# A change to a kernel

A Trainium2 kernel in raw Bass. Each change is traced through the code before it is run; then its result is given, and at the end why.

## The inputs

From the reference program:

~~~python
kernel_name = 'mk_gnn_preln_d2_gnn_r32_1e99b1'
~~~

The reference program's inputs, by name, type and shape:

~~~text
x: float32 [50000, 128]
src: int32 [25000]
dst: int32 [25000]
L0_gnn_W0: float32 [128, 128]
L0_gnn_b0: float32 [128]
L0_gnn_cw0: float32 [4]
L0_gnn_cb0: float32 [1]
L0_gnn_a0: float32 [1]
L0_gnn_g0: float32 [128]
L0_gnn_be0: float32 [128]
L0_gnn_blank0: float32 [128]
L0_gnn_W1: float32 [128, 128]
L0_gnn_b1: float32 [128]
L0_gnn_cw1: float32 [4]
L0_gnn_cb1: float32 [1]
L0_gnn_a1: float32 [1]
L0_gnn_g1: float32 [128]
L0_gnn_be1: float32 [128]
L0_gnn_blank1: float32 [128]
L1_gnn_W_msg: float32 [128, 128]
L1_gnn_b_msg: float32 [128]
L1_gnn_W_ih: float32 [384, 128]
L1_gnn_W_hh: float32 [384, 128]
L1_gnn_b_ih: float32 [384]
L1_gnn_b_hh: float32 [384]
~~~

## The kernel

This version passes the check below. Parts that the changes do not touch are left out, as marked.

~~~python
from contextlib import ExitStack
import concourse.bass as bass
from concourse import mybir
F32 = mybir.dt.float32
BF16 = mybir.dt.bfloat16
I32 = mybir.dt.int32
ALU = mybir.AluOpType
ACT = mybir.ActivationFunctionType
AX = mybir.AxisListType
P = 128
N, D, E = 50000, 128, 25000
LO, HI = 128, 392
NPAD = LO * HI
EC = 196
EPAD = P * EC
EREM = E - (P - 1) * EC
RT = 8
NCH = NPAD // (P * RT)
LASTP = (N - (NCH - 1) * P * RT) // RT
EQ = EC // NCH
JG = 14
NG = EC // JG
CW = 512
# ... lines 24 to 30 left out
class Steps:
    def __init__(self, eng, sem):
        self.eng, self.sem, self.base, self.n = eng, sem, 0, 0
    def mark(self, ins):
        ins.then_inc(self.sem, 1)
        self.n += 1
    def here(self):
        return self.base + self.n
    def wait(self):
        self.eng.wait_ge(self.sem, self.here())
# ... lines 41 to 51 left out
def chunk_loop(eng, body, n=NCH, steps=None, per=0, peel=2):
    for i in range(peel):
        body(i, i % 2, i // 2)
    def both(k):
        body(2 * k + peel, 0, k + peel // 2)
        body(2 * k + peel + 1, 1, k + peel // 2)
    engine_loop(eng, (n - peel) // 2, both, steps, 2 * per)
    if n % 2:
        body(n - 1, 0, n // 2)
def two_halves(eng, first, second, half=EPAD // CW, tail=0):
    for c in range(3):
        first(c, c % 2, c // 2)
    def a(k):
        first(2 * k + 3, 1, k + 1)
        first(2 * k + 4, 0, k + 2)
# ... lines 67 to 72 left out
    for c in range(2 * half - tail, 2 * half):
        second(c, c % 2, c // 2)
def behind(par, use, lag):
    return (par - lag) % 2, use - (lag + 1 - par) // 2
# ... lines 77 to 83 stand in the diff
    def pb(name, shape, dt=F32, c=ctx):
        return c.enter_context(nc.psum_tensor(name, shape, dt))
    def sem(name):
        return ctx.enter_context(nc.semaphore(name))
# ... lines 88 to 96 left out
    with ctx:
        ident = sb("ident", [P, P])
        identb = sb("identb", [P, P], BF16)
# ... lines 100 to 104 left out
        iota_w = sb("iota_w", [P, HI])
# ... lines 106 to 118 left out
        node_pos = sb("node_pos", [P, HI], I32)
# ... lines 120 to 133 left out
        with c1:
            iw_i = sb("iw_i", [P, HI], I32, c1)
# ... lines 136 to 147 left out
            def _(sp):
                sp.wait_ge(s_ms, 2)
                m = (P - 1) * EC
                for t, s, o in ((edge_src, src, 0), (edge_dst, dst, 1)):
# ... lines 152 to 157 left out
                loads.append(sp.dma_start(edge_dst[1:P, 0:1], dst[0:m].rearrange("(p j) -> p j", j=EC)[:, EC - 1:EC],
                                          allow_slow_non_contiguous=True))
                for i in range(2):
                    W, b, cw, cb, a, g, be, bl = conv[i]
# ... lines 162 to 165 left out
                for ins in loads:
                    ins.then_inc(s_ld, 16)
            NLOAD = 9 + 16
            @block.gpsimd
            def _(pool):
                nc.gpsimd.memset(edge_src[:], NPAD).then_inc(s_ms, 1)
                nc.gpsimd.memset(edge_dst[:], -1).then_inc(s_ms, 1)
                nc.gpsimd.iota(iw_i[:], [[1, HI]], base=0, channel_multiplier=0).then_inc(s_io, 1)
                nc.gpsimd.iota(ip_i[:], [[1, 1]], base=0, channel_multiplier=1).then_inc(s_io, 1)
            @block.vector
            def _(dve):
# ... lines 177 to 180 left out
                st.mark(nc.vector.tensor_copy(iota_w[:], iw_i[:]))
                st.mark(nc.vector.tensor_copy(iota_p[:], ip_i[:]))
                st.wait()
                st.mark(nc.vector.tensor_scalar(ident[:], iota_w[:, 0:P], iota_p[:, 0:1], None, ALU.is_equal))
                st.mark(nc.vector.tensor_scalar(identb[:], iota_w[:, 0:P], iota_p[:, 0:1], None, ALU.is_equal))
                st.mark(nc.vector.tensor_scalar(later[:], iota_w[:, 0:P], iota_p[:, 0:1], None, ALU.is_gt))
                st.mark(nc.vector.tensor_scalar(row0[:], ones[:], iota_p[:, 0:1], 0.0, ALU.mult, ALU.is_equal))
                st.mark(nc.vector.tensor_scalar(ones_last[:], ones[:], iota_p[:, 0:1], float(LASTP),
                                                ALU.mult, ALU.is_lt))
                dve.wait_ge(s_ld, 16 * NLOAD)
                for i in range(2):
                    st.mark(nc.vector.tensor_scalar(blw[i][:], ones[:], blc[i][:, 0:1], None, ALU.mult))
                st.mark(nc.vector.tensor_copy(dstf[:], edge_dst[:]))
                for at, e in ((src_at, edge_src[:, 0:EC]), (dst_at, edge_dst[:, 1:EC + 1])):
# ... lines 195 to 201 left out
                    st.mark(nc.vector.tensor_scalar(tmpf[:], tmpf[:], float(HI), None, ALU.mult))
# ... lines 203 to 208 left out
                st.mark(nc.vector.tensor_tensor(same1[:], dstf[:, 1:EC + 3], dstf[:, 2:EC + 4], ALU.is_equal))
                st.mark(nc.vector.tensor_tensor(same2[:], dstf[:, 1:EC + 1], dstf[:, 3:EC + 3], ALU.is_equal))
                st.mark(nc.vector.tensor_tensor(tmpf[:], dstf[:, 1:EC + 1], dstf[:, 0:EC], ALU.is_equal))
# ... lines 212 to 215 left out
                st.mark(nc.vector.scalar_tensor_tensor(put_idx[:], tmpf[:], float(FAR), dstf[:, 1:EC + 1],
                                                       ALU.mult, ALU.add))
# ... lines 218 to 221 left out
                for i in range(2):
                    st.mark(nc.vector.tensor_scalar(blank_o[i][:], blank_p[i][:], cwb[i][:, 0:1], cbb[i][:, 0:1],
                                                    ALU.mult, ALU.add))
                for m in range(1, 4):
                    st.wait()
                    for i in range(2):
                        st.mark(nc.vector.scalar_tensor_tensor(blank_o[i][:], blank_p[i][:], cwb[i][:, m:m + 1],
                                                               blank_o[i][:], ALU.mult, ALU.add))
# ... lines 230 to 233 left out
                st.wait()
            @block.tensor
            def _(pe):
# ... lines 237 to 242 stand in the diff
        s_pad = sem("s2_pad")
        s_stat = sem("s2_stat")
        s_root = sem("s2_root")
        s_cols = sem("s2_cols")
        s_rows = sem("s2_rows")
        s_hout = [sem("s2_h0"), sem("s2_h1")]
# ... lines 249 to 254 stand in the diff
        s_cnt = sem("s2_cnt")
        s_run = sem("s2_run")
        s_look = sem("s2_look")
        s_red = sem("s2_red")
        cnt_lo = sb("cnt_lo", [P, 2, HI])
        c2 = ExitStack()
        with c2:
            xb = [sb(f"xb{i}", [P, RT, D], F32, c2) for i in range(2)]
            hb = [sb(f"hb{i}", [P, RT, D], F32, c2) for i in range(2)]
            stats = sb("stats", [P, RT, 6], F32, c2)
            mv = sb("mv", [P, 2, RT, 2], F32, c2)
            root = sb("root", [P, 2, RT], F32, c2)
            cols = sb("ln_cols", [P, 2, 2, RT], F32, c2)
            allsrc = sb("allsrc", [P, EPAD], I32, c2)
            srcf = sb("srcf", [P, EC], F32, c2)
# ... lines 270 to 289 stand in the diff
                sp.dma_start(allsrc[:, 0:E], src.partition_broadcast(P)).then_inc(s_all, 16)
                xf = x[0:(NCH - 1) * P * RT, :].rearrange("(c p t) f -> c p t f", p=P, t=RT)
                of = [o_tab[i].rearrange("(c p t) f -> c p (t f)", p=P, t=RT) for i in range(2)]
                def load(i, par, use):
                    sp.wait_ge(s_xfree[par], use + 1)
                    sp.dma_start(xb[par][:], xf[bass.ds(i, 1)].rearrange("c p t f -> (c p) t f")
                                 ).then_inc(s_xin[par], 16)
                    for q in range(2):
                        sp.dma_start(of[q][bass.ds(i, 1)].rearrange("c p n -> (c p) n"), filled[q][:]
                                     ).then_inc(s_fill, 16)
                chunk_loop(sp, load, NCH - 1)
# ... lines 301 to 304 left out
                for q in range(2):
                    sp.dma_start(of[q][NCH - 1], filled[q][:]).then_inc(s_fill, 16)
                sp.wait_ge(s_fill, 16 * 2 * NCH)
# ... lines 308 to 313 stand in the diff
            def _(dve):
                st = Steps(dve, s_dv2)
                ev = allsrc[:, :].rearrange("p (q j) -> p q j", j=EC)
                st.mark(nc.vector.memset(cnt_lo[:, 0], 0.0))
                st.mark(nc.vector.tensor_copy(srcf[:], edge_src[:, 0:EC]))
                st.mark(nc.vector.tensor_scalar(tmpi[:], edge_src[:, 0:EC], LO - 1, None, ALU.bitwise_and))
                st.wait()
                st.mark(nc.vector.tensor_copy(lof[:], tmpi[:]))
                st.wait()
                st.mark(nc.vector.tensor_scalar(tmpi[:], edge_src[:, 0:EC], 7, None, ALU.logical_shift_right))
                st.wait()
# ... lines 325 to 370 stand in the diff
                    st.mark(nc.vector.reciprocal(cols[:, par, 0, :], root[:, par, :]))
                    st.wait()
                    st.mark(nc.vector.scalar_tensor_tensor(cols[:, par, 1, :], mv[:, par, :, 0], -1.0,
                                                           cols[:, par, 0, :], ALU.mult, ALU.mult))
                    st.wait()
                    dve.sem_inc(s_cols, 1)
                chunk_loop(dve, chunk, NCH, st, DV)
                reduce(NCH - 1, 0)
                st.wait()
                st.mark(nc.vector.tensor_tensor(occ[:], within[:], before[:], ALU.add))
# ... lines 381 to 392 stand in the diff
                    nc.tensor.matmul(psL[q][:], hotT[:, q % 2, :], cnt_lo[:, q % 2, :], start=True, stop=True
                                     ).then_inc(s_look, 1)
                def chunk(i, par, use):
                    for q in range(EQ):
                        column(EQ * i + q, q, par, isinstance(i, int) and i == q == 0)
                chunk_loop(pe, chunk)
            @block.scalar
            def _(act):
# ... lines 401 to 403 left out
                def chunk(i, par, use):
                    def column(q):
                        j = EQ * i + q
                        act.wait_ge(s_hotT, j + 1)
                        nc.scalar.activation(hotT[:, q % 2, :], psT[:], ACT.Copy).then_inc(s_hotc, 1)
                        act.wait_ge(s_cnt, j + 1)
                        nc.scalar.activation(cnt_lo[:, (q + 1) % 2, :], psC[:], ACT.Copy).then_inc(s_run, 1)
                    column(0)
                    column(1)
                    act.wait_ge(s_stat, i + 1)
                    nc.scalar.activation(root[:, par], mv[:, par, :, 1], ACT.Sqrt, bias=epsc[:, 0:1]
                                         ).then_inc(s_root, 1)
                    column(2)
                    column(3)
                    act.wait_ge(s_cols, i + 1)
                    need(act, s_hout[par], 16 * use)
                    for t in range(RT):
                        nc.scalar.activation(hb[par][:, t, :], xb[par][:, t, :], ACT.Relu,
                                             bias=cols[:, par, 1, t:t + 1], scale=cols[:, par, 0, t:t + 1]
                                             ).then_inc(s_rows, 1)
                    act.wait_ge(s_rows, RT * (i + 1))
                    act.sem_inc(s_xfree[par], 1)
                    act.dma_start(hf[bass.ds(i, 1)].rearrange("c p n -> (c p) n"),
                                  hb[par][:].rearrange("p t f -> p (t f)")).then_inc(s_hout[par], 16)
# ... lines 428 to 433 stand in the diff
        node_look = sb("node_look", [P, HI, 2], I32)
        pay0 = sb("pay0", [P, EC, 2], I32)
        c3 = ExitStack()
        with c3:
            has = sb("has", [P, HI], F32, c3)
            ones_w = sb("ones_w", [P, HI], F32, c3)
            upto_hi = sb("upto_hi", [P, 2, HI], F32, c3)
            rank = sb("rank", [P, 2, HI], F32, c3)
            late = sb("late", [P, HI], F32, c3)
            ps = [pb(f"ps3_{i}", [P, HI], F32, c3) for i in range(4)]
            block = c3.enter_context(nc.Block())
            @block.vector
            def _(dve):
# ... lines 447 to 451 left out
                st.mark(nc.vector.tensor_scalar(late[:], iota_w[:], float(LO), iota_p[:, 0:1], ALU.mult, ALU.add))
                st.wait()
                dve.wait_ge(s_pe3, 4)
                for q in range(2):
                    st.mark(nc.vector.tensor_tensor_scan(upto_hi[:, q], ones_w[:], ps[2 * q][:], 0.0,
                                                         ALU.mult, ALU.add))
# ... lines 458 to 464 left out
                st.mark(nc.vector.tensor_scalar(late[:], late[:], upto_hi[:, 1, HI - 1:HI], None, ALU.add))
# ... lines 466 to 468 left out
                st.mark(nc.vector.tensor_tensor(rank[:, 1], rank[:, 1], has[:], ALU.mult))
# ... lines 470 to 472 left out
                st.mark(nc.vector.tensor_scalar(late[:], rank[:, 1], float(EPAD), float(-NPAD), ALU.is_ge, ALU.mult))
# ... lines 474 to 489 left out
            def _(sp):
                sp.wait_ge(s_dv3, 5)
                sp.dma_start(sort_tab.rearrange("(p j) w -> p j w", j=EC), pay0[:]).then_inc(s_out3, 16)
# ... lines 493 to 498 stand in the diff
            s_tk = sem(name + "_tk")
            ib = sb(name + "_ib", [P, 2, JG], I32, cbuf)
            rb = sb(name + "_rb", [P, 2, JG, 2], I32, cbuf)
            st = Steps(pool, s_cp)
            def group(i, par, use):
# ... lines 504 to 506 left out
                st.mark(nc.gpsimd.tensor_copy(ib[:, par], idx[:, bass.ds(JG * i, JG)]))
                if scatter:
                    st.mark(nc.gpsimd.tensor_copy(rb[:, par], cols[:, bass.ds(JG * i, JG), :]))
# ... lines 510 to 512 left out
            def take(i, par):
                st.mark(nc.gpsimd.tensor_copy(cols[:, bass.ds(JG * i, JG), :], rb[:, par]))
# ... lines 515 to 540 left out
        def convolve(layer):
# ... lines 542 to 554 left out
            with c:
# ... lines 556 to 569 left out
                def _(pool):
# ... lines 571 to 575 left out
                    def gather(i, par):
                        pool.wait_ge(s_done, i + 1)
                        pool.wait_ge(s_halo, i + 1)
                        st.mark(nc.gpsimd.tensor_copy(gi[:, par], gat_src[:, bass.ds(JG * i + 3, JG)]))
# ... lines 580 to 585 left out
                    def scatter(i, par, use):
                        need(pool, s_sc[par], 16 * JG * use)
                        st.mark(nc.gpsimd.tensor_copy(pi[:, par], put_idx[:, bass.ds(JG * i, JG)]))
# ... lines 589 to 600 left out
                    chunk_loop(pool, group, NG, st, 2)
# ... lines 602 to 605 left out
                def _(act):
                    act.sem_inc(s_halo, 2)
                    bl = blank_p[layer][:].unsqueeze(1)
                    def group(i, par, use):
# ... lines 610 to 613 left out
                        nc.scalar.activation(ms1[:, par], same1[:, bass.ds(JG * i, JG + 2)], ACT.Copy
                                             ).then_inc(s_fb, 1)
                        nc.scalar.activation(ms2[:, par], same2[:, bass.ds(JG * i, JG)], ACT.Copy).then_inc(s_fb, 1)
# ... lines 617 to 621 left out
                    chunk_loop(act, group, NG)
                @block.vector
                def _(dve):
# ... lines 625 to 629 left out
                    def group(i, par, use):
# ... lines 631 to 644 left out
                        need(dve, s_sc[par], 16 * JG * use)
# ... lines 646 to 657 left out
                        st.mark(nc.vector.tensor_scalar(ob[par][:], ob[par][:], cw[:, 0:1], cb[:, 0:1],
                                                        ALU.mult, ALU.add))
                        for q, v in enumerate((lo14, A[:], H2[par][:])):
                            st.wait()
                            st.mark(nc.vector.scalar_tensor_tensor(ob[par][:], v, cw[:, q + 1:q + 2], ob[par][:],
                                                                   ALU.mult, ALU.add))
# ... lines 664 to 668 left out
                    chunk_loop(dve, group, NG, st, group_marks)
        def statistics(layer, pool_work=None):
# ... lines 671 to 679 left out
            with c:
# ... lines 681 to 692 left out
                def _(sp):
                    def load(i, par, use):
                        sp.wait_ge(s_fr[par], use + 1)
                        for t, v in ((hb, hv), (ob, ov)):
                            sp.dma_start(t[par][:], v[bass.ds(i, 1)].rearrange("c p n -> (c p) n")
                                         ).then_inc(s_in[par], 16)
                    chunk_loop(sp, load)
# ... lines 700 to 704 left out
                def _(dve):
                    st = Steps(dve, s_dv)
                    def chunk(i, par, use):
                        dve.wait_ge(s_in[par], 32 * (use + 1))
                        nc.vector.scalar_tensor_tensor(ob[par][:], hb[par][:], ab[layer][:, 0:1], ob[par][:],
                                                       ALU.mult, ALU.add).then_inc(s_u, 1)
                    chunk_loop(dve, chunk)
# ... lines 712 to 716 left out
                    st.mark(nc.vector.tensor_scalar(tot[:], tot[:], 1.0 / N, None, ALU.mult))
                    st.wait()
                    st.mark(nc.vector.tensor_tensor(var[:], tot[:, 0, :], tot[:, 0, :], ALU.mult))
# ... lines 720 to 727 left out
                    st.mark(nc.vector.tensor_tensor(bn_s[layer][:], rt[:], gb[layer][:], ALU.mult))
                    st.wait()
                    st.mark(nc.vector.tensor_tensor(var[:], tot[:, 0, :], bn_s[layer][:], ALU.mult))
# ... lines 731 to 734 left out
                def _(act):
                    def chunk(i, par, use):
                        act.wait_ge(s_u, i + 1)
                        act.wait_ge(s_fr[par], use + 1)
                        nc.scalar.activation(sq[par][:], ob[par][:], ACT.Square).then_inc(s_q, 1)
                    chunk_loop(act, chunk)
# ... lines 741 to 743 left out
                def _(pe):
                    for par in range(2):
                        pe.sem_inc(s_fr[par], 1)
                    def chunk(i, par, use):
                        first, last = (isinstance(i, int) and i == v for v in (0, NCH - 1))
                        w = ones_last if last else ones
                        for t, s, ps in ((ob, s_u, psU), (sq, s_q, psQ)):
                            pe.wait_ge(s, i + 1)
                            for q in range(2):
                                ins = nc.tensor.matmul(ps[:], w[:], t[par][:, 512 * q:512 * (q + 1)],
                                                       start=first and q == 0, stop=last and q == 1,
                                                       skip_group_check=True)
                        ins.then_inc(s_pe, 1)
                        pe.wait_ge(s_pe, i + 1)
                        pe.sem_inc(s_fr[par], 1)
                    chunk_loop(pe, chunk)
        bn_s = [sb(f"bn_s{i}", [P, D]) for i in range(2)]
        bn_t = [sb(f"bn_t{i}", [P, D]) for i in range(2)]
        def apply0(pool_work):
# ... lines 763 to 767 left out
            with c:
# ... lines 769 to 773 left out
                def _(sp):
                    def load(i, par, use):
                        need(sp, s_out[par], 16 * use)
                        for t, v in ((hb, hv), (ob, ov)):
                            sp.dma_start(t[par][:], v[bass.ds(i, 1)].rearrange("c p t f -> (c p) t f")
                                         ).then_inc(s_in[par], 16)
                    chunk_loop(sp, load)
# ... lines 781 to 784 left out
                def _(act):
                    def store(i, par, use):
                        act.wait_ge(s_r, i + 1)
                        act.dma_start(wv[bass.ds(i, 1)].rearrange("c p t f -> (c p) t f"), ob[par][:]
                                      ).then_inc(s_out[par], 16)
                    chunk_loop(act, store)
# ... lines 791 to 793 left out
                def _(dve):
# ... lines 795 to 797 left out
                    def chunk(i, par, use):
                        dve.wait_ge(s_in[par], 32 * (use + 1))
                        normalise(nc, st, hb[par], ob[par][:], ab[0], sc, sh)
                        st.wait()
                        dve.sem_inc(s_r, 1)
                    chunk_loop(dve, chunk, NCH, st, 4)
        def apply1():
# ... lines 805 to 813 left out
            with c:
# ... lines 815 to 827 left out
                def _(sp):
                    def load(i, par, use):
                        last = isinstance(i, int) and i == NCH - 1
                        sp.wait_ge(s_free, i + 1)
                        for t, v in ((hb, hv), (ob, ov)) + (() if last else ((xb, xv),)):
                            sp.dma_start(t[par][:], v[bass.ds(i, 1)].rearrange("c p t f -> (c p) t f")
# ... lines 834 to 839 left out
                    chunk_loop(sp, load)
                @block.vector
                def _(dve):
# ... lines 843 to 845 left out
                    st.mark(nc.vector.tensor_scalar(number[:], iota_w[:, 0:RT], float(P), iota_p[:, 0:1],
                                                    ALU.mult, ALU.add))
# ... lines 848 to 851 left out
                    def chunk(i, par, use):
                        last = isinstance(i, int) and i == NCH - 1
                        dve.wait_ge(s_in[par], 48 * (use + 1) + (16 if last else 0))
                        need(dve, s_out[par], 16 * RT * use)
                        st.mark(nc.vector.tensor_copy(rb[par][:, :, D].bitcast(I32), number[:]))
                        normalise(nc, st, hb[par], ob[par][:], ab[1], sc, sh)
                        st.mark(nc.vector.tensor_scalar(number[:], number[:], float(P * RT), None, ALU.add))
                        st.wait()
                        st.mark(nc.vector.tensor_tensor(rb[par][:, :, 0:D], ob[par][:], xb[par][:], ALU.add))
                        st.wait()
                        dve.sem_inc(s_r, 1)
                        dve.sem_inc(s_free, 1)
                    chunk_loop(dve, chunk, NCH, st, 7)
                @block.gpsimd
                def _(pool):
                    st = Steps(pool, s_cp)
                    def chunk(i, par, use):
                        if isinstance(i, int) and i == NCH - 1:
                            pool.wait_ge(s_free, NCH - 2 + 1)
                            nc.gpsimd.memset(xb[0][:], 0.0).then_inc(s_pad, 1)
                        need(pool, s_out[par], 16 * RT * use)
                        st.mark(nc.gpsimd.tensor_copy(pi[:, par], node_pos[:, bass.ds(RT * i, RT)]))
                        st.wait()
                        pool.wait_ge(s_r, i + 1)
                        pool.sem_inc(s_tk, 1)
                        for t in range(RT):
                            pool.indirect_dma_start(x2_tab, bass.IndirectOffsetOnAxis(ap=pi[:, par, t:t + 1], axis=0),
                                                    rb[par][:, t, :], None).then_inc(s_out[par], 16)
                    chunk_loop(pool, chunk, NCH, st, 1)
# ... lines 881 to 888 stand in the diff
            pf = sb("pf", [P, EC], F32, c4)
            pi4 = sb("pi4", [P, EC], I32, c4)
            pj4 = sb("pj4", [P, EC], I32, c4)
# ... lines 892 to 895 left out
            def _(dve):
                st = Steps(dve, s_dv4)
                def do(ins):
                    st.mark(ins)
# ... lines 900 to 907 left out
                do(nc.vector.scalar_tensor_tensor(pf[:], pg[:], float(EC), ph[:], ALU.mult, ALU.add))
                do(nc.vector.tensor_copy(pg[:], edge_src[:, 0:EC]))
                do(nc.vector.tensor_scalar(pg[:], pg[:], float(NPAD), None, ALU.is_ge))
                do(nc.vector.scalar_tensor_tensor(sort_at[:], pg[:], float(FAR), pf[:], ALU.mult, ALU.add))
                do(nc.vector.tensor_copy(pair[:, :, 0], pair[:, :, 1]))
# ... lines 913 to 919 stand in the diff
        wmsg = sb("wmsg", [P, D])
        bmsg = sb("bmsg", [P, D])
        bih = sb("bih", [P, 3])
# ... lines 923 to 932 left out
        TPC = CW // P
# ... lines 934 to 951 left out
        with c5:
# ... lines 953 to 961 left out
            psT = [pb(f"i_psT{i}", [P, TPC, P], F32, c5) for i in range(2)]
# ... lines 963 to 966 left out
            def _(sp):
# ... lines 968 to 972 left out
                for ins in loads:
                    ins.then_inc(s_w, 16)
                def chunk(i, par, use):
                    need(sp, s_relu, TPC * (i - 1))
                    sp.dma_start(xb[par][:], x2v[bass.ds(i, 1)].rearrange("c p t w -> (c p) t w")
                                 ).then_inc(s_xin[par], 16)
                    if not isinstance(i, int) or i >= 2:
                        store_h(i - 2, par)
                    if not isinstance(i, int) or i >= 3:
                        store_m(i - 3, 1 - par)
                def store_h(i, par):
                    sp.wait_ge(s_hT, i + 1)
                    sp.dma_start(htv[:, bass.ds(i, 1), :].rearrange("f c n -> f (c n)"), hT[par][:]
                                 ).then_inc(s_hst[par], 16)
                def store_m(i, par):
                    sp.wait_ge(s_me, i + 1)
                    sp.dma_start(msgv[0][bass.ds(i, 1)].rearrange("c p n -> (c p) n"),
                                 mb[par][:].rearrange("p t f -> p (t f)")).then_inc(s_mst[par], 16)
                chunk_loop(sp, chunk, NPC, peel=4)
# ... lines 992 to 1003 left out
            def _(dve):
                st = Steps(dve, s_dv)
                def do(ins):
                    st.mark(ins)
# ... lines 1008 to 1017 left out
                def evacuate(i, par, use):
                    dve.wait_ge(s_pm, i + 1)
                    need(dve, s_mst[par], 16 * use)
                    nc.vector.tensor_tensor(mb[par][:], psM[par][:], bmsg[:].unsqueeze(1).to_broadcast([P, TPC, D]),
                                            ALU.add).then_inc(s_me, 1)
                def chunk(i, par, use):
                    dve.wait_ge(s_xin[par], 16 * (use + 1))
                    for t in range(TPC):
                        st.mark(nc.vector.bn_stats(stats[:, t, :], xb[par][:, t, 0:D]))
                    st.wait()
                    dve.sem_inc(s_tk, 1)
                    for t in range(TPC):
                        st.mark(nc.vector.bn_aggr(mv[:, par, t, :], stats[:, t, :]))
                    st.wait()
                    dve.sem_inc(s_stat, 1)
                    if not isinstance(i, int) or i >= 2:
                        evacuate(i - 2, *behind(par, use, 2))
                    dve.wait_ge(s_root, i + 1)
                    st.mark(nc.vector.reciprocal(cols[:, par, 0, :], root[:, par, :]))
                    st.wait()
                    st.mark(nc.vector.scalar_tensor_tensor(cols[:, par, 1, :], mv[:, par, :, 0], -1.0,
                                                           cols[:, par, 0, :], ALU.mult, ALU.mult))
                    st.wait()
                    dve.sem_inc(s_cols, 1)
                chunk_loop(dve, chunk, NPC, st, 2 * TPC + 2)
# ... lines 1043 to 1045 left out
            def _(act):
                def copy_state(i, par, use):
                    act.wait_ge(s_tr, TPC * (i + 1))
                    need(act, s_hst[par], 16 * use)
                    need(act, s_pm, i - 1)
                    nc.scalar.activation(hT[par][:].rearrange("f (p t) -> f t p", t=TPC), psT[par][:], ACT.Copy
                                         ).then_inc(s_hT, 1)
                def chunk(i, par, use):
                    act.wait_ge(s_stat, i + 1)
                    nc.scalar.activation(root[:, par], mv[:, par, :, 1], ACT.Sqrt, bias=epsc[:, 0:1]
                                         ).then_inc(s_root, 1)
                    if not isinstance(i, int) or i >= 1:
                        copy_state(i - 1, *behind(par, use, 1))
                    act.wait_ge(s_cols, i + 1)
                    need(act, s_tr, TPC * (i - 1))
                    for t in range(TPC):
                        nc.scalar.activation(rb[par][:, t, :], xb[par][:, t, 0:D], ACT.Relu,
                                             bias=cols[:, par, 1, t:t + 1], scale=cols[:, par, 0, t:t + 1]
                                             ).then_inc(s_relu, 1)
                chunk_loop(act, chunk, NPC)
                copy_state(NPC - 1, 1, NPC // 2 - 1)
            @block.tensor
            def _(pe):
# ... lines 1069 to 1071 left out
                def messages(i, par, use):
                    pe.wait_ge(s_hT, i + 1)
                    need(pe, s_me, i - 1)
                    for t in range(TPC):
                        ins = nc.tensor.matmul(psM[par][:, t, :], hT[par][:, t:CW:TPC], wmsg[:], start=True, stop=True)
                    ins.then_inc(s_pm, 1)
                def chunk(i, par, use):
                    pe.wait_ge(s_relu, TPC * (i + 1))
                    need(pe, s_hT, i - 1)
                    for t in range(TPC):
                        nc.tensor.transpose(psT[par][:, t, :], rb[par][:, t, :], ident[:]).then_inc(s_tr, 1)
                    if not isinstance(i, int) or i >= 1:
# ... lines 1084 to 1089 stand in the diff
        s_g = [sem("r_g0"), sem("r_g1")]
        s_ib = sem("r_ib")
        s_clr = sem("r_clear")
        s_hn, s_pr, s_pz, s_pi = sem("r_hn"), sem("r_pr"), sem("r_pz"), sem("r_pi")
# ... lines 1094 to 1103 left out
        with c6:
# ... lines 1105 to 1132 left out
            def _(sp):
                def step(s, src_m, dst_m, last):
                    done = NPC * s
                    def load(c, par):
                        sp.dma_start(hin[par][:], htv[:, bass.ds(c, 1), :].rearrange("f c n -> f (c n)")
                                     ).then_inc(s_hin[par], 16)
                    def store_m(c, par):
                        sp.wait_ge(s_me, done + c + 2)
                        sp.dma_start(msgv[dst_m][bass.ds(c, 1)].rearrange("c p n -> (c p) n"),
                                     mb[par][:].rearrange("p t f -> p (t f)")).then_inc(s_mst[par], 16)
                    def load_x2(c, par, use):
                        need(sp, s_fin[par], 16 * TPC * use)
                        sp.dma_start(x2b[par][:], x2v[bass.ds(c, 1)].rearrange("c p t w -> (c p) t w")
                                     ).then_inc(s_x2[par], 16)
                    def chunk(c, par, use):
                        sp.wait_ge(s_d1, done + c + 1)
                        sp.sem_inc(s_tk, 1)
                        if not isinstance(c, int) or c < NPC - 2:
                            load(c + 2, par)
                        if not last:
                            sp.wait_ge(s_h, done + c + 3)
                            sp.dma_start(htv[:, bass.ds(c, 1), :].rearrange("f c n -> f (c n)"), hnew[par][:]
                                         ).then_inc(s_hst[par], 16)
                        if not isinstance(c, int) or c >= 1:
                            if not last:
                                store_m(c - 1, 1 - par)
                            elif not isinstance(c, int) or c < NPC - 1:
                                load_x2(c + 1, *behind(par, use, -1))
# ... lines 1161 to 1165 left out
                    two_halves(sp, chunk, chunk, tail=2)
# ... lines 1167 to 1173 left out
            def _(pool):
# ... lines 1175 to 1177 left out
                def step(s, src_m, dst_m, last):
# ... lines 1179 to 1187 left out
                    def gather(c, par):
                        pool.wait_ge(s_sel, TQ * (HALF * s + c + 1))
                        pool.sem_inc(s_tk, 1)
                        nc.gpsimd.tensor_copy(ib[:, par], srow[:, bass.ds(TQ * c, TQ)]).then_inc(s_ib, 1)
# ... lines 1192 to 1197 left out
                    def clear(c):
                        pool.wait_ge(s_pi, HALF * s + c - HALF + 1)
                        pool.sem_inc(s_tk, 1)
                        nc.gpsimd.tensor_copy(agg[:, bass.ds(CW * (c - HALF), CW)], zero[:]).then_inc(s_clr, 1)
                    def first(c, par, use):
# ... lines 1203 to 1210 left out
                    two_halves(pool, first, second)
# ... lines 1212 to 1218 left out
            def _(pe):
                def step(s, src_m, dst_m, last):
                    done = NPC * s
                    def finish(c, par):
                        pe.wait_ge(s_h, done + c + 3)
                        pe.wait_ge(s_me, done + c + 1)
                        for t in range(TPC):
                            if last:
                                ins = nc.tensor.transpose(psM[:, t, :], hnew[par][:, t:CW:TPC], ident[:])
                            else:
                                ins = nc.tensor.matmul(psM[:, t, :], hnew[par][:, t:CW:TPC], wmsg[:],
                                                       start=True, stop=True)
                        ins.then_inc(s_pm, 1)
                    def gates(c, par, use, edges):
# ... lines 1233 to 1236 left out
                        for g, ps, free, sig in ((0, psR, s_r, s_pr), (1, psZ, s_z, s_pz)):
                            pe.wait_ge(free, done + c + 1)
                            ins = nc.tensor.matmul(ps[:], whh[:, g * D:(g + 1) * D], hin[par][:], start=True,
                                                   stop=not edges)
                            if edges:
                                ins = nc.tensor.matmul(ps[:], wih[:, g * D:(g + 1) * D],
                                                       agg[:, bass.ds(CW * (c - HALF), CW)], start=False, stop=True)
                            ins.then_inc(sig, 1)
                        if edges:
                            pe.wait_ge(s_t2, HALF * s + c - HALF + 1)
                            nc.tensor.matmul(psI[:], wih[:, 2 * D:3 * D], agg[:, bass.ds(CW * (c - HALF), CW)],
# ... lines 1248 to 1255 left out
                    def first(c, par, use):
# ... lines 1257 to 1265 left out
                    two_halves(pe, first, second)
# ... lines 1267 to 1269 left out
            def _(act):
                act.sem_inc(s_r, 1)
                act.sem_inc(s_z, 1)
                def step(s, src_m, dst_m, last):
                    done = NPC * s
                    def select(c):
                        act.wait_ge(s_sb, HALF * s + c)
                        for q in range(TQ):
                            nc.scalar.activation(dist[:, q, :], iota_w[:, 0:SW], ACT.Abs,
                                                 bias=lrank[:, bass.ds(TQ * c + q, 1)]).then_inc(s_di, 1)
                        act.wait_ge(s_di, TQ * (HALF * s + c + 1))
                        act.wait_ge(s_sel, TQ * (HALF * s + c + 2))
                        nc.scalar.activation(sel[:], dist[:], ACT.Relu, bias=1.0, scale=-1.0).then_inc(s_sb, 1)
                    def chunk(c, par, edges):
                        if not edges:
                            select(c)
                        act.wait_ge(s_pr, done + c + 1)
                        nc.scalar.activation(rs[par][:], psR[:], ACT.Sigmoid, bias=brz[:, 0:1]).then_inc(s_r, 1)
                        act.wait_ge(s_pz, done + c + 1)
                        act.wait_ge(s_d2, done + c)
                        nc.scalar.activation(zs[par][:], psZ[:], ACT.Sigmoid, bias=brz[:, 1:2]).then_inc(s_z, 1)
                        act.wait_ge(s_h, done + c + 1)
                        if edges:
                            act.wait_ge(s_t2, HALF * s + c - HALF + 2)
                        else:
                            act.wait_ge(s_t1, done + c + 3)
                        nc.scalar.activation(ns[par][:], ts[par][:], ACT.Tanh, bias=bih[:, 2:3]).then_inc(s_n, 1)
                    two_halves(act, lambda c, par, use: chunk(c, par, False), lambda c, par, use: chunk(c, par, True))
                steps(act, step)
            @block.vector
            def _(dve):
# ... lines 1301 to 1308 left out
                def step(s, src_m, dst_m, last):
                    done = NPC * s
                    chunks = HALF * s
                    def ranks(c):
                        _, at = nc.values_load_multi_w_load_instructions(
                            base[0:1, bass.ds(TQ * c, TQ)], [mybir.EngineType.DVE], min_val=0, max_val=E,
                            skip_runtime_bounds_check_because="ranks of sources, counted in stage 3, are within 0 .. E")
                        return at
                    def add(c, q, at):
# ... lines 1318 to 1320 left out
                        nc.vector.tensor_tensor(agg[:, bass.ds(at[q], SW)], psS[q // 2][:, q % 2, 0:SW],
                                                agg[:, bass.ds(at[q], SW)], ALU.add).then_inc(s_ev, 1)
                    def evacuate(c, par, use):
                        dve.wait_ge(s_pm, done + c + 1)
                        if last:
                            dve.wait_ge(s_x2[par], 16 * (use + 1))
                            need(dve, s_fin[par], 16 * TPC * use)
# ... lines 1328 to 1332 left out
                    def hidden(c, par, edges):
                        dve.wait_ge(s_hn, done + c + 1)
                        dve.wait_ge(s_r, done + c + 2)
                        nc.vector.scalar_tensor_tensor(ts[par][:], psHN[par][:], bhh[:, 2:3], rs[par][:],
                                                       ALU.add, ALU.mult).then_inc(s_t1, 1)
# ... lines 1338 to 1341 left out
                    def update(c, par, use, between=()):
# ... lines 1343 to 1350 left out
                        nc.vector.tensor_tensor(dsb[:], dsb[:], zs[par][:], ALU.mult).then_inc(s_d2, 1)
# ... lines 1352 to 1357 left out
                    def first(c, par, use):
# ... lines 1359 to 1381 left out
                    two_halves(dve, first, second)
# ... lines 1383 to 1394 left out
_CONV = ["W", "b", "cw", "cb", "a", "g", "be", "blank"]
_GRU = ["W_msg", "b_msg", "W_ih", "W_hh", "b_ih", "b_hh"]
def kernel(**inputs):
# ... lines 1398 to 1408 left out
    x, src, dst = given("x"), given("src"), given("dst")
    conv = [[given(f"L0_gnn_{p}{i}", p == "W") for p in _CONV] for i in range(2)]
    gru = [given(f"L1_gnn_{p}", p.startswith("W_")) for p in _GRU]
# ... lines 1412 to 1415 left out
~~~

## The check

Each version is built for the chip and then run in the instruction-level simulator with its race detector on. The run must end, and the outputs must be finite and agree with the reference within bounds. A version can fail by a data race, a semaphore race, a deadlock, NaN or inf, wrong values, a read of memory that it has not written, or a refusal by the build. The simulator fills memory that was never written with NaN and refuses most reads of bytes that still belong to an earlier tile.

## Change 1, to the kernel above

~~~diff
--- before.py
+++ after.py
@@ -77,7 +77,7 @@
 def need(eng, sem, value):
     if not (isinstance(value, int) and value <= 0):
         eng.wait_ge(sem, value)
-def build(nc, x, src, dst, conv, gru, out):
+def build(nc, x, src, dst, conv, gru, out, upto=99):
     ctx = ExitStack()
     def sb(name, shape, dt=F32, c=ctx):
         return c.enter_context(nc.sbuf_tensor(name, shape, dt))
@@ -237,6 +237,8 @@
                 pe.wait_ge(s_dv, 11)
                 for i in range(2):
                     nc.tensor.matmul(pbl[i][:], blw[i][:], wt[i][:], start=True, stop=True).then_inc(s_pe, 1)
+        if upto <= 1:
+            return
         s_fill = sem("s2_fill")
         s_xin = [sem("s2_x0"), sem("s2_x1")]
         s_xfree = [sem("s2_xf0"), sem("s2_xf1")]
@@ -249,6 +251,8 @@
         s_dv2 = sem("s2_dve")
         s_tick = sem("s2_tick")
         s_all = sem("s2_allsrc")
+        s_dig = sem("s2_digits")
+        s_stage = sem("s2_stage")
         s_hot = sem("s2_hot")
         s_hotT = sem("s2_hotT")
         s_hotc = sem("s2_hotc")
@@ -270,20 +274,21 @@
             lof = sb("lof", [P, EC], F32, c2)
             hif = sb("hif", [P, EC], F32, c2)
             tmpi = sb("tmpi", [P, EC], I32, c2)
-            hot_lo = sb("hot_lo", [P, EQ, P], BF16, c2)
+            hot_lo = sb("hot_lo", [P, 2, EQ, P], BF16, c2)
             hot_hi = sb("hot_hi", [P, 2, EQ, HI], BF16, c2)
+            dig = sb("dig", [P, 2, EQ, 2], F32, c2)
             hotT = sb("hotT", [P, 2, P], F32, c2)
             earlier = sb("earlier", [P, P], F32, c2)
             within = sb("within", [P, EC], F32, c2)
             before = sb("before", [P, EC], F32, c2)
             sums = sb("sums", [P, 2, EQ], F32, c2)
-            junk = sb("junk", [P, P], F32, c2)
-            junk2 = sb("junk2", [P, HI], F32, c2)
+            junk = sb("junk", [P, 2, P], F32, c2)
+            junk2 = sb("junk2", [P, 2, HI], F32, c2)
             psT = pb("psT", [P, P], BF16, c2)
             psC = pb("psC", [P, HI], F32, c2)
             psL = [pb(f"psL{i}", [P, HI], F32, c2) for i in range(EQ)]
             block = c2.enter_context(nc.Block())
-            DV = 2 * RT + 4 + 4 * EQ
+            DV = 2 * RT + 4 + EQ
             @block.sync
             def _(sp):
                 sp.wait_ge(s_pad, 1)
@@ -308,6 +313,23 @@
             @block.gpsimd
             def _(pool):
                 nc.gpsimd.memset(allsrc[:, E:EPAD], NPAD).then_inc(s_pad, 1)
+                pool.wait_ge(s_dig, 1)
+                pool.sem_inc(s_tick, 1)
+                def chunk(i, par, use):
+                    need(pool, s_cnt, EQ * (i - 1))
+                    pool.wait_ge(s_red, EQ * i)
+                    pool.sem_inc(s_tick, 1)
+                    nc.gpsimd.tensor_copy(dig[:, par, :, 0], lof[:, bass.ds(EQ * i, EQ)]).then_inc(s_stage, 1)
+                    nc.gpsimd.tensor_copy(dig[:, par, :, 1], hif[:, bass.ds(EQ * i, EQ)]).then_inc(s_stage, 1)
+                    pool.wait_ge(s_stage, 2 * (i + 1))
+                    pool.sem_inc(s_tick, 1)
+                    for q in range(EQ):
+                        nc.gpsimd.tensor_scalar(hot_lo[:, par, q, :], iota_w[:, 0:P], dig[:, par, q, 0:1], None,
+                                                ALU.is_equal).then_inc(s_hot, 1)
+                        nc.gpsimd.tensor_scalar(hot_hi[:, par, q, :], iota_w[:], dig[:, par, q, 1:2], None,
+                                                ALU.is_equal).then_inc(s_hot, 1)
+                chunk_loop(pool, chunk)
+                pool.wait_ge(s_hot, 2 * EC)
                 pool.wait_ge(s_xfree[0], NCH // 2 + 1)
                 nc.gpsimd.memset(xb[0][96:P], 0.0).then_inc(s_pad, 1)
             @block.vector
@@ -325,46 +347,38 @@
                 st.mark(nc.vector.tensor_copy(hif[:], tmpi[:]))
                 st.mark(nc.vector.tensor_scalar(earlier[:], iota_w[:, 0:P], iota_p[:, 0:1], None, ALU.is_lt))
                 st.wait()
+                dve.sem_inc(s_dig, 1)
                 dve.sem_inc(s_run, 1)
                 dve.sem_inc(s_red, EQ)
                 dve.wait_ge(s_all, 16)
                 def reduce(i, par):
                     for q in range(EQ):
                         dve.wait_ge(s_look, EQ * i + q + 1)
-                        st.wait()
-                        ins = nc.vector.tensor_tensor_reduce(
-                            out=junk2[:], in0=psL[q][:], in1=hot_hi[:, par, q, :], scale=1.0, scalar=0.0,
-                            op0=ALU.mult, op1=ALU.add, accum_out=sums[:, 0, q:q + 1])
-                        st.mark(ins)
-                        st.wait()
-                        dve.sem_inc(s_red, 1)
+                        dve.wait_ge(s_red, EQ * i + q + EQ - 1)
+                        nc.vector.tensor_tensor_reduce(
+                            out=junk2[:, q % 2], in0=psL[q][:], in1=hot_hi[:, par, q, :], scale=1.0, scalar=0.0,
+                            op0=ALU.mult, op1=ALU.add, accum_out=sums[:, 0, q:q + 1]).then_inc(s_red, 1)
+                    dve.wait_ge(s_red, EQ * i + 2 * EQ)
                     st.mark(nc.vector.tensor_copy(before[:, bass.ds(EQ * i, EQ)], sums[:, 0, :]))
                 def chunk(i, par, use):
                     first = isinstance(i, int) and i == 0
-                    for q in range(EQ):
-                        j = EQ * i + q
-                        if not first:
-                            dve.wait_ge(s_cnt, EQ * (i - 1) + q + 1)
-                        st.mark(nc.vector.tensor_scalar(hot_lo[:, q, :], iota_w[:, 0:P], lof[:, bass.ds(j, 1)], None,
-                                                        ALU.is_equal))
-                        st.mark(nc.vector.tensor_scalar(hot_hi[:, par, q, :], iota_w[:], hif[:, bass.ds(j, 1)], None,
-                                                        ALU.is_equal))
-                        st.wait()
-                        dve.sem_inc(s_hot, 1)
-                        st.mark(nc.vector.scalar_tensor_tensor(
-                            junk[:], ev[:, :, bass.ds(j, 1)].rearrange("p q j -> p (q j)"), srcf[:, bass.ds(j, 1)],
-                            earlier[:], ALU.is_equal, ALU.mult, accum_out=sums[:, 1, q:q + 1]))
-                    st.wait()
-                    st.mark(nc.vector.tensor_copy(within[:, bass.ds(EQ * i, EQ)], sums[:, 1, :]))
                     dve.wait_ge(s_xin[par], 16 * (use + 1))
                     for t in range(RT):
                         st.mark(nc.vector.bn_stats(stats[:, t, :], xb[par][:, t, :]))
-                    st.wait()
+                    for q in range(EQ):
+                        if q >= 2:
+                            dve.wait_ge(s_dv2, st.here() - 1)
+                        st.mark(nc.vector.scalar_tensor_tensor(
+                            junk[:, q % 2], ev[:, :, bass.ds(EQ * i + q, 1)].rearrange("p q j -> p (q j)"),
+                            srcf[:, bass.ds(EQ * i + q, 1)], earlier[:], ALU.is_equal, ALU.mult,
+                            accum_out=sums[:, 1, q:q + 1]))
+                    dve.wait_ge(s_dv2, st.here() - EQ)
                     dve.sem_inc(s_tick, 1)
                     for t in range(RT):
                         st.mark(nc.vector.bn_aggr(mv[:, par, t, :], stats[:, t, :]))
                     st.wait()
                     dve.sem_inc(s_stat, 1)
+                    st.mark(nc.vector.tensor_copy(within[:, bass.ds(EQ * i, EQ)], sums[:, 1, :]))
                     if not first:
                         reduce(i - 1, 1 - par)
                     dve.wait_ge(s_root, i + 1)
@@ -381,12 +395,12 @@
                 st.wait()
             @block.tensor
             def _(pe):
-                def column(j, q, par2, start=False):
-                    pe.wait_ge(s_hot, j + 1)
+                def column(j, q, par, start=False):
+                    pe.wait_ge(s_hot, 2 * (j + 1))
                     pe.wait_ge(s_hotc, j)
-                    nc.tensor.transpose(psT[:], hot_lo[:, q, :], identb[:]).then_inc(s_hotT, 1)
+                    nc.tensor.transpose(psT[:], hot_lo[:, par, q, :], identb[:]).then_inc(s_hotT, 1)
                     pe.wait_ge(s_run, j + 1)
-                    nc.tensor.matmul(psC[:], hot_lo[:, q, :], hot_hi[:, par2, q, :], start=start, stop=True,
+                    nc.tensor.matmul(psC[:], hot_lo[:, par, q, :], hot_hi[:, par, q, :], start=start, stop=True,
                                      skip_group_check=True).then_inc(s_cnt, 1)
                     pe.wait_ge(s_hotc, j + 1)
                     pe.wait_ge(s_red, j + 1)
@@ -428,6 +442,8 @@
                 chunk_loop(act, chunk)
                 act.wait_ge(s_hout[0], 16 * (NCH // 2 + 1))
                 act.wait_ge(s_hout[1], 16 * (NCH // 2))
+        if upto <= 2:
+            return
         s_dv3 = sem("s3_dve")
         s_pe3 = sem("s3_pe")
         s_out3 = sem("s3_out")
@@ -493,6 +509,8 @@
                 sp.wait_ge(s_dv3, 22)
                 sp.dma_start(node_tab.rearrange("(p j) w -> p j w", j=HI), node_look[:]).then_inc(s_out3, 16)
                 sp.wait_ge(s_out3, 32)
+        if upto <= 3:
+            return
         def pool_columns(pool, name, cbuf, table, idx, cols, scatter):
             s_cp = sem(name + "_cp")
             s_dma = [sem(name + "_d0"), sem(name + "_d1")]
@@ -881,8 +899,14 @@
                     pool.wait_ge(s_out[0], 16 * RT * (NCH // 2 + 1))
                     pool.wait_ge(s_out[1], 16 * RT * (NCH // 2))
         convolve(0)
+        if upto <= 4:
+            return
         statistics(0, lambda pool, c: pool_columns(pool, "lks", c, node_tab, src_at, look, False))
+        if upto <= 5:
+            return
         apply0(lambda pool, c: pool_columns(pool, "lkd", c, node_tab, dst_at, pair, False))
+        if upto <= 6:
+            return
         s_dv4 = sem("s4_dve")
         c4 = ExitStack()
         with c4:
@@ -913,7 +937,11 @@
                 do(nc.vector.tensor_copy(pair[:, :, 1], look[:, :, 1]))
         convolve(1)
         statistics(1, lambda pool, c: pool_columns(pool, "srt", c, sort_tab, sort_at, pair, True))
+        if upto <= 7:
+            return
         apply1()
+        if upto <= 8:
+            return
         W_msg, b_msg, W_ih, W_hh, b_ih, b_hh = gru
         wih = sb("wih", [P, 3 * D])
         whh = sb("whh", [P, 3 * D])
@@ -1084,6 +1112,8 @@
                         messages(i - 1, *behind(par, use, 1))
                 chunk_loop(pe, chunk, NPC)
                 messages(NPC - 1, 1, NPC // 2 - 1)
+        if upto <= 9:
+            return
         HALF = NPC // 2
         TQ = EC // HALF
         s_hin = [sem("r_hin0"), sem("r_hin1")]
~~~

### Trace

1. Hunks in order.
 - `build` gains `upto=99`, and `if upto <= k: return` lines appear between stages.
 - New semaphores `s_dig` and `s_stage`.
 - `hot_lo` becomes [P,2,EQ,P]. `dig` [P,2,EQ,2] F32 is new. `junk` and `junk2` get two slots.
 - `DV` becomes `2*RT + 4 + EQ`.
 - The gpsimd body gains a chunk loop that writes `dig`, `hot_lo` and `hot_hi`.
 - The vector body loses the one-hot builds, reorders its chunk, and puts `then_inc(s_red, 1)` on the reductions.
 - PE waits on `2 * (j + 1)` and reads `hot_lo[:, par, q, :]`.

2. The `upto` returns. The printed default is 99, so every `upto <= k` is false unless a caller passes a value. The call inside `kernel` is left out and the diff does not touch it, so the full kernel is still built.

3. Space. `hot_lo` grows by 4·128·2 = 1024 B, `dig` adds 64 B, `junk` 512 B and `junk2` 1568 B, together 3168 B per partition. The largest resident of this stage, `allsrc`, is 25088·4 = 100352 B; `xb` and `hb` take 8192 B each and `hot_hi` 6272 B. Nothing printed brings this stage near 208 KiB. PSUM tensors are unchanged. Two more semaphores are added; the total is not visible.

4. Constants. NPAD = 50176, NCH = 49, EQ = 4, EC = 196. Marks per full chunk: 8 `bn_stats`, 4 `scalar_tensor_tensor`, 8 `bn_aggr`, 1 `within` copy, 1 `before` copy, 1 reciprocal, 1 final product = 24. `DV` = 16+4+4 = 24. Chunk 0 has 23, but it is peeled, as the old chunk 0 without its reduce was. The count agrees.

5. Are the GpSimd operands legal? Inputs `iota_w`, `lof`, `hif` and `dig` and outputs `hot_lo` and `hot_hi` are all SBUF, so the rule that GpSimd cannot reach PSUM is kept. The scalar `dig[:, par, q, 0:1]` is [P,1] F32. Values 0 and 1 are exact in BF16.

6. Who writes the digits before Pool reads them? DVE writes `lof` and `hif`, then `st.wait()`, then `dve.sem_inc(s_dig, 1)`; Pool does `pool.wait_ge(s_dig, 1)`. `iota_w` comes from the earlier block. `dig` is written by two copies with `then_inc(s_stage, 1)`, and `pool.wait_ge(s_stage, 2 * (i + 1))` asks 2 at i=0, 48 at i=23, 98 at i=48. Every `dig` byte is written and landed before its scalar read.

7. Can Pool overwrite a slot still being read? Chunk i reuses the slot of i-2. `need(pool, s_cnt, EQ * (i - 1))` gives 4 at i=2: chunk 0's four psC matmuls are complete, and each transpose precedes its matmul on PE. DVE's reduction reads `hot_hi`. `s_red` starts at 4; after reduce(0) it is 8, and Pool at i=2 waits 8. At i=48 it waits 192 = 4 + 4·47, meaning reduce(46) finished. The `dig` reads of i-2 are finished too, since those matmuls waited on `s_hot`. Exact in each case.

8. Does PE read too early? Column j needs both one-hots of j, so 2(j+1) increments: 2 at j=0, 392 at j=195. The Trainium skill, in "TensorE: Matmul & The Clock Gate", states that GpSimd is strict FIFO per Q7, and the "GPSIMD Engine Reference" states that an instruction completes only when all eight cores are done. An intermediate count therefore names a definite prefix, and only Pool raises `s_hot`.

9. The removed DVE waits. The old `s_hot` increment also told PE that the `cnt_lo[:, 0]` memset was finished. Does PE now read it unordered? PE's `pe.wait_ge(s_run, j + 1)` needs the DVE `sem_inc(s_run, 1)`, which follows `st.wait()` after the memset, and it stands before the psL matmul. ACT's first write to slot 0 (j=1) follows `s_cnt` 2, hence the same chain. The old wait on `s_cnt` guarded only `hot_lo` and `hot_hi`, which DVE no longer writes.

10. DVE statistics and equality pass. `stats` from chunk i-1 was consumed before later full waits. For q=2, `st.here() - 1` covers the eight `bn_stats` and q=0, so `junk[:, 0]` is free; for q=3 it covers q=1, so `junk[:, 1]` is free. `st.here() - EQ` then covers all eight `bn_stats` before `bn_aggr`. The `within` copy follows `st.wait()`, so all four accumulators have landed. The next chunk's writes to `sums[:, 1]` follow the waits after the reciprocal.

11. Reductions. For reduce(i), q waits `s_red` ≥ 4i+q+3, while all earlier reductions make 4i+q+4, so exactly the last one may be open. It uses the other `junk2` slot and another `sums` column. At reduce(0), q=2 waits 5, meaning q=0 is complete. Before the copy, `EQ * i + 2 * EQ` is 8 for i=0 and 200 for i=48, equal to 4 + 4(i+1). The earlier `before` copy was waited on after the reciprocal. PE's `s_red` ≥ j+1 at j=4 asks 5: reduce of column 0 has finished with `psL[0]`. The increment sits on the reading instruction, so it marks completion.

12. Does a cycle form? DVE chunk i signals `s_stat`, then reduce(i-1) needs `s_look` 4i, which is PE chunk i-1. That needs Pool chunk i-1 (gated on reduce(i-3)), reduce(i-2), and ACT's four columns of i-1, which precede ACT's wait on `s_cols`. ACT's columns 0 and 1 of chunk i progress as reduce(i-1) advances, then ACT gives `s_root`. Each edge leads to earlier work.

13. The last load. Pool chunk 48 needs `s_cnt` 188 and reduce(46), which runs in DVE chunk 47, before the last `xb[0]`. Then `s_hot` 392 is Pool's own, and `s_xfree[0]` ≥ 25 is 1 plus par-0 chunks 0..46 (24 of them). The memset follows and releases `s_pad`. The SP lines after it are left out but unchanged. No cycle.

14. `s_tick` is now raised by DVE and Pool. Could a wait be met by either? No printed line waits on it in this stage, so that question has no object.

15. Forecast. The riskiest new access is Pool rewriting `hot_hi[:, par]` under DVE's reduction two chunks back, closed by `pool.wait_ge(s_red, EQ * i)` with the initial 4. No fault is found; leftover risk lies in unseen semaphore totals and the builder's treatment of the Pool comparison. A pass is expected.

Verdict before the run: it passes the check (chance of passing: 85 in 100).

### Result

The version passed the check.

## Why change 1 passed

A near version failed with a data race:

~~~text
RaceCondition: Serialization hazard (Pool instruction with Q7 core 6 writing SBUF partitions 96-111 then Pool instruction with Q7 core 0 writing SBUF partitions 96-111): the earlier instruction is Pool instruction #403 and engine Pool is only synchronized with Pool instructions through #387 when the current instruction issues; two Q7 cores both reading, or both writing, the same 16 SBUF partitions at the same time can corrupt data and hang the Pool engine (seen on trn2 hardware). Make the Pool engine wait for the earlier instruction's completion before it issues the current one.
Earlier instruction:
[cut]
~~~

From that version to this one:

~~~diff
--- before.py
+++ after.py
@@ -253,4 +253,5 @@
         s_all = sem("s2_allsrc")
         s_dig = sem("s2_digits")
+        s_stage = sem("s2_stage")
         s_hot = sem("s2_hot")
         s_hotT = sem("s2_hotT")
@@ -276,4 +277,5 @@
             hot_lo = sb("hot_lo", [P, 2, EQ, P], BF16, c2)
             hot_hi = sb("hot_hi", [P, 2, EQ, HI], BF16, c2)
+            dig = sb("dig", [P, 2, EQ, 2], F32, c2)
             hotT = sb("hotT", [P, 2, P], F32, c2)
             earlier = sb("earlier", [P, P], F32, c2)
@@ -317,12 +319,16 @@
                     need(pool, s_cnt, EQ * (i - 1))
                     pool.wait_ge(s_red, EQ * i)
+                    pool.sem_inc(s_tick, 1)
+                    nc.gpsimd.tensor_copy(dig[:, par, :, 0], lof[:, bass.ds(EQ * i, EQ)]).then_inc(s_stage, 1)
+                    nc.gpsimd.tensor_copy(dig[:, par, :, 1], hif[:, bass.ds(EQ * i, EQ)]).then_inc(s_stage, 1)
+                    pool.wait_ge(s_stage, 2 * (i + 1))
+                    pool.sem_inc(s_tick, 1)
                     for q in range(EQ):
-                        nc.gpsimd.tensor_scalar(hot_lo[:, par, q, :], iota_w[:, 0:P],
-                                                lof[:, bass.ds(EQ * i + q, 1)], None, ALU.is_equal
-                                                ).then_inc(s_hot, 1)
-                        nc.gpsimd.tensor_scalar(hot_hi[:, par, q, :], iota_w[:],
-                                                hif[:, bass.ds(EQ * i + q, 1)], None, ALU.is_equal
-                                                ).then_inc(s_hot, 1)
+                        nc.gpsimd.tensor_scalar(hot_lo[:, par, q, :], iota_w[:, 0:P], dig[:, par, q, 0:1], None,
+                                                ALU.is_equal).then_inc(s_hot, 1)
+                        nc.gpsimd.tensor_scalar(hot_hi[:, par, q, :], iota_w[:], dig[:, par, q, 1:2], None,
+                                                ALU.is_equal).then_inc(s_hot, 1)
                 chunk_loop(pool, chunk)
+                pool.wait_ge(s_hot, 2 * EC)
                 pool.wait_ge(s_xfree[0], NCH // 2 + 1)
                 nc.gpsimd.memset(xb[0][96:P], 0.0).then_inc(s_pad, 1)
~~~

The place most likely to break is the end of the Pool body. `nc.gpsimd.memset(xb[0][96:P], 0.0)` starts at partition 96, so its cores are counted from there: core 0 writes partitions 96-111. In the one-hot builds, which start at partition 0, core 6 writes those same partitions. The message states the deciding rule: Pool must wait for the earlier instruction's completion before issuing the other. The GPSIMD page agrees that consecutive Pool instructions are not a barrier between cores.

Here `pool.wait_ge(s_hot, 2 * EC)` asks for 392, which is 49 chunks times 8 increments, so every one-hot instruction has completed before the memset issues. The near version lacks that line. Its next wait, `pool.wait_ge(s_xfree[0], NCH // 2 + 1)`, asks 25: the initial 1 plus the 24 par-0 chunks 0..46 that ACT has finished reading, which says nothing of the last builds. The message names core 6 then core 0 on partitions 96-111, and instruction #403 as unwaited; that #403 is one of the last builds is likely.

In the kernel before the change, DVE built the one-hots, and in this stage Pool had only the `allsrc` memset, starting at partition 0, before this one. SP's printed `sp.wait_ge(s_pad, 1)` stands before the `allsrc` load, whose `s_all` DVE awaits.

The other new lines stage the digits through `dig`, ordered by `pool.wait_ge(s_stage, 2 * (i + 1))`. Direct reads of `lof` and `hif` with the drain wait kept were not run.

On a chip. No chip run of this version is shown, and a pass in the simulator leaves that open.

The trace in hindsight. The forecast was right, but the riskiest place was missed. Step 13 has the deciding line, "`s_hot` 392 is Pool's own", yet treats it only as a possible cycle; it never asks why the memset at partition 96 needs it. Step 15 is false where it says "The riskiest new access is Pool rewriting `hot_hi[:, par]`": the run of the near version faults the memset after the builds, closed by `pool.wait_ge(s_hot, 2 * EC)`. The recounts hold: 3168 B of growth, 24 marks, 2(j+1) up to 392, `s_red` 192 at i=48, 25 on `s_xfree[0]`. Step 2 rests on the left-out call in `kernel`, and steps 3 and 15 leave the semaphore total open; the pass settles that the build accepts space, semaphores and the Pool comparison.

To carry over. When work is moved onto Pool, compare the start partitions of neighbouring Pool instructions: where different Q7 cores touch the same 16 partitions, look for a wait on the earlier one's completion.
